# A change to a kernel

A Trainium2 kernel in Tile for eight cores. Each change is traced through the code before it is run; then its result is given, and at the end why.

## The inputs

From the reference program:

~~~python
kernel_name = 'mk_prb_d1_jaxref_r4_321df6'
_drawn_inputs = setup_float32
def setup_float32(seed: int=0):
    np.random.seed(seed)
    _w = jnp.asarray
    def _L0_attn_setup():
        import jax, jax.numpy as jnp
        import numpy as np
        NUM_HEADS = 16
        ROPE_BASE = 10000.0
        def _rotate_half(x):
            half = x.shape[-1] // 2
            x1, x2 = (x[..., :half], x[..., half:])
            return jnp.concatenate((-x2, x1), axis=-1)
        def _rope_cos_sin(seq_len, dim, dtype):
            inv_freq = 1.0 / ROPE_BASE ** (jnp.arange(0, dim, 2, dtype=jnp.float32) / dim)
            t = jnp.arange(seq_len, dtype=jnp.float32)
            freqs = jnp.einsum('i,j->ij', t, inv_freq)
            emb = jnp.concatenate((freqs, freqs), axis=-1)
            return (emb.astype(dtype), None)
        key = jax.random.key(0)
        k1, k2, k3 = jax.random.split(key, 3)
        B, S, D = (4, 256, 512)
        return {'hidden_states': jax.random.normal(k1, (B, S, D), dtype=jnp.float32), 'w_qkv': jax.random.normal(k2, (3 * D, D), dtype=jnp.float32) * 0.02, 'b_qkv': jax.random.normal(k3, (3 * D,), dtype=jnp.float32) * 0.02}
    _L0_attn_in = _L0_attn_setup()
    def _L0_ffn_setup():
        import jax, jax.numpy as jnp
        import numpy as np
        GROUP_SIZE = 64
        def ternary_quant(w_fp32, g=GROUP_SIZE):
            w = w_fp32.astype(jnp.bfloat16)
            w_g = w.reshape(-1, g)
            scale = jnp.clip(jnp.mean(jnp.abs(w_g), axis=-1, keepdims=True), 1e-08, None)
            q = jnp.clip(jnp.round(w_g / scale), -1, 1)
            w_hat = (q * scale).reshape(w.shape)
            return w + jax.lax.stop_gradient(w_hat - w)
        def rms_norm(x):
            eps = jnp.finfo(x.dtype).eps.astype(jnp.float32)
            xf = x.astype(jnp.float32)
            inv = jax.lax.rsqrt(jnp.mean(xf * xf, axis=-1, keepdims=True) + eps)
            return (xf * inv).astype(x.dtype)
        key = jax.random.key(0)
        k1, k2, k3 = jax.random.split(key, 3)
        B, S, D = (2, 512, 512)
        H = 4 * D
        x = jax.random.normal(k1, (B, S, D), dtype=jnp.float32).astype(jnp.bfloat16)
        w_gate_up = jax.random.normal(k2, (2 * H, D), dtype=jnp.float32) * 0.02
        w_proj = jax.random.normal(k3, (D, H), dtype=jnp.float32) * 0.02
        return {'x': x, 'w_gate_up': w_gate_up, 'w_proj': w_proj}
    _L0_ffn_in = _L0_ffn_setup()
    _d = {'L0_attn_hidden_states': _L0_attn_in['hidden_states'], 'L0_attn_w_qkv': _L0_attn_in['w_qkv'], 'L0_attn_b_qkv': _L0_attn_in['b_qkv'], 'L0_ffn_w_gate_up': _L0_ffn_in['w_gate_up'], 'L0_ffn_w_proj': _L0_ffn_in['w_proj']}
    _x0 = _d['L0_attn_hidden_states']
    _d['L0_attn_hidden_states'] = jax.random.normal(jax.random.fold_in(jax.random.key(0), 1), (1, 4096, 512), dtype=_x0.dtype)
    del _x0
    return _d
def setup_float32(seed=0):
    import zlib
    import numpy as np
    out = dict(_drawn_inputs(seed))
    spreads = {}
    factors = {'L0_attn_w_qkv': 2.983, 'L0_attn_b_qkv': 3.284}
    for name, (base, spread) in spreads.items():
        noise = np.random.default_rng([zlib.crc32(name.encode()), seed]).standard_normal(out[name].shape)
        drawn = base * np.exp(spread * noise) if base else spread * noise
        out[name] = jnp.asarray(drawn.astype(out[name].dtype))
    for name, factor in factors.items():
        out[name] = (out[name] * factor).astype(out[name].dtype)
    return out
def setup_inputs():
    return {k: jnp.asarray(v).astype(jnp.bfloat16) for k, v in setup_float32(0).items()}
~~~

## The kernel

This version passes the check below. Parts that the changes do not touch are left out, as marked.

~~~python
import math
import numpy as np
import concourse.bass as bass
from concourse import mybir
F32 = mybir.dt.float32
BF = mybir.dt.bfloat16
I32 = mybir.dt.int32
ALU = mybir.AluOpType
ACT = mybir.ActivationFunctionType
AX = mybir.AxisListType
ENG = mybir.EngineType
GROUPS = [list(range(8))]
EIGHT = ("core_a", "core_b", "hbm")
S, D, HD = 4096, 512, 32
SCALE = 1.0 / math.sqrt(HD)
TOP = 86.0
PAIR_LIMIT = (TOP / SCALE) ** 2 * 0.97
VS = 2.0 ** -20
L_LOW, L_HIGH, L_FLOOR = VS * math.exp(-50.0), VS * math.exp(TOP - 0.5), 1e-32
MAGIC = 12582912.0
LN_EPS = 1e-5
RMS_EPS = float(np.finfo(np.float32).eps)
# ... lines 23 to 29 left out
def rope_tables():
# ... lines 31 to 35 left out
    return np.tile(c, (4, 1)).astype(np.float32), np.tile(s, (4, 1)).astype(np.float32)
def kernel(tc, ins, outs):
# ... lines 38 to 47 left out
    bones_d = nc.inline_tensor(np.kron(np.eye(4), np.ones((32, 1))).astype(ml_dtypes.bfloat16), name="bones")
    PSUM = bass.MemoryType.PSUM
    with (
        tc.tile_pool(name="const", bufs=1) as cp,
        tc.tile_pool(name="work", bufs=2) as wk,
        tc.tile_pool(name="pp", bufs=6) as ppool,
        tc.tile_pool(name="psS", bufs=3, space=PSUM) as psS,
        tc.tile_pool(name="psV", bufs=1, space=PSUM) as psV,
        tc.tile_pool(name="psF", bufs=1, space=PSUM) as psF,
        tc.tile_pool(name="scratch", bufs=1, space=bass.MemoryType.DRAM) as dp,
    ):
        xT = [cp.tile([128, 8, 4, 128], BF, name=f"xT{i}") for i in range(4)]
        orecv = [xT[s // 2][:, 4 * (s % 2):4 * (s % 2) + 4].rearrange("p r k t -> p (r k t)").rearrange("p (r f) -> p r f", r=8)
                 for s in range(8)]
        wgu = cp.tile([128, 4, 8, 4, 128], BF, name="wgu")
        wp = cp.tile([128, 8, 2, 512], BF, name="wp")
        frecv = [cp.tile([128, 8, 64], BF, name=f"frecv{i}") for i in range(4)]
        fsend = [cp.tile([128, 8, 64], BF, name=f"fsend{i}") for i in range(4)]
        QK = cp.tile([128, S], BF, name="QK")
        KQ = cp.tile([128, S], BF, name="KQ")
        V = cp.tile([128, 32, 2, 33], BF, name="V")
        hT = cp.tile([128, 16, 512], BF, name="hT")
        xn, gu_raw, gu_q, guT = (hT[:, 4 * a:4 * a + 4, :] for a in range(4))
        mine = cp.tile([128, 4, 4, 128], BF, name="mine")
        xt = cp.tile([128, 4, 512], BF, name="xt")
        attn = cp.tile([128, 8, 256], BF, name="attn")
        qk_d = dp.tile([128, S], BF, name="qk_d")
        wp_raw = cp.tile([128, 4, 256], BF, name="wp_raw")
        wp_q = cp.tile([128, 4, 256], BF, name="wp_q")
        wpT = cp.tile([128, 2, 512], BF, name="wpT")
        ident = cp.tile([128, 128], BF, name="ident")
        bones = cp.tile([128, 4], BF, name="bones")
        wq_raw = cp.tile([128, 512], BF, name="wq_raw")
        wv_raw = cp.tile([64, 512], BF, name="wv_raw")
        wA = cp.tile([128, 4, 128], BF, name="wA")
        wV = cp.tile([128, 4, 64], BF, name="wV")
        bqk = cp.tile([128, 1], BF, name="bqk")
        bcol = cp.tile([128, 1], F32, name="bcol")
        bv = cp.tile([1, 64], BF, name="bv")
        bvrow = cp.tile([1, 512], BF, name="bvrow")
        mhalf = cp.tile([128, 4], F32, name="mhalf")
        cmask = cp.tile([128, 2, 128], F32, name="cmask")
        onesrow = cp.tile([1, 128], BF, name="onesrow")
        ones32 = cp.tile([128, 128], F32, name="ones32")
        ssacc = cp.tile([128, 512], F32, name="ssacc")
        rr = cp.tile([128, 4], F32, name="rr")
        rstd = cp.tile([128, 4], F32, name="rstd")
        kp = cp.tile([1, 2], F32, name="kp")
        run = cp.tile([1, 1], F32, name="run")
        lall = cp.tile([128, 64], F32, name="lall")
        gfin = cp.tile([128, 1], F32, name="gfin")
        cnt = cp.tile([128, 1], I32, name="cnt")
        order = tc.manual_schedule()
# ... lines 101 to 112 left out
        def load_cs(i):
            cs[i] = wk.tile([128, 2, 1024], BF, name="cs")
# ... lines 115 to 126 left out
        warm = cp.tile([1, 1], F32, name="warm")
# ... lines 128 to 137 left out
        with coll as cc:
            def gather(sem, dst, src, dst_tile):
                inc = cc.remote_dma_broadcast_einops(dst, src, remote_sem=cc.sems[sem], repeat="R p f -> S p R f")
                cc.wait_inc(cc.sems[sem], inc, acquire=[dst_tile])
            tq = psS.tile([128, 4, 128], BF, name="tq", tag="S")
            for kd in range(4):
                nc.tensor.transpose(tq[:, kd, :], wq_raw[:, 128 * kd:128 * kd + 128], ident[:])
            tv = psS.tile([128, 4, 64], BF, name="tv", tag="S")
# ... lines 146 to 150 left out
            def ln_stats(i):
                st = wk.tile([128, 6], F32, name="st")
                mv = wk.tile([128, 2], F32, name="mv", bufs=4)
                nc.vector.bn_stats(st[:], xt[:, i, :])
                nc.vector.bn_aggr(mv[:], st[:])
                nc.vector.tensor_scalar(mv[:, 1:2], mv[:, 1:2], LN_EPS, None, op0=ALU.add)
                nc.gpsimd.tensor_tensor(rstd[:, i:i + 1], mv[:, 1:2], mhalf[:, 0:1], op=ALU.pow)
                mvs.append(mv)
            def ln_apply(i):
                nc.vector.tensor_scalar(xn[:, i, :], xt[:, i, :], mvs[i][:, 0:1], rstd[:, i:i + 1],
                                        op0=ALU.subtract, op1=ALU.mult)
                tp = psS.tile([128, 4, 128], BF, name="tp", tag="S")
                for kd in range(4):
                    nc.tensor.transpose(tp[:, kd, :], xn[:, i, 128 * kd:128 * kd + 128], ident[:])
                nc.scalar.copy(mine[:, i, :, :], tp[:])
            def send_x(i):
                gather(i, xT[i][:].rearrange("p r k t -> p r (k t)"), mine[:, i, :, :].rearrange("p k t -> p (k t)"), xT[i][:])
            quant = {}
            def quant_a(key, raw, qt, n):
                g = n // 64
                src = raw.rearrange("p (g e) -> p g e", e=64)
                sc = cp.tile([128, g], F32, name=f"sc{key}")
                scb = cp.tile([128, g], BF, name=f"scb{key}")
                inv = cp.tile([128, g], F32, name=f"inv{key}")
                nc.vector.tensor_reduce(sc[:], src, axis=AX.X, op=ALU.add, apply_absolute_value=True)
                nc.vector.tensor_scalar(scb[:], sc[:], 1.0 / 64, 1e-8, op0=ALU.mult, op1=ALU.max)
                nc.vector.reciprocal(inv[:], scb[:])
                q = qt.rearrange("p (g e) -> p g e", e=64)
                nc.gpsimd.tensor_tensor(q, src, inv[:].unsqueeze(2).to_broadcast([128, g, 64]), op=ALU.mult)
                quant[key] = (qt, q, scb, g)
            def quant_b(key):
                qt, q, scb, g = quant[key]
                nc.vector.tensor_scalar(qt, qt, MAGIC, MAGIC, op0=ALU.add, op1=ALU.subtract)
                nc.vector.tensor_scalar(qt, qt, 1.0, -1.0, op0=ALU.min, op1=ALU.max)
                nc.gpsimd.tensor_tensor(q, q, scb[:].unsqueeze(2).to_broadcast([128, g, 64]), op=ALU.mult)
            def gu_send(m):
                tw = psF.tile([128, 4, 128], BF, name="tw", tag="F")
                for kd in range(4):
                    nc.tensor.transpose(tw[:, kd, :], gu_q[:, m, 128 * kd:128 * kd + 128], ident[:])
                dst = guT[:, m, :].rearrange("p (k t) -> p k t", k=4)
                nc.scalar.copy(dst, tw[:])
                gather(4 + m, wgu[:, m].rearrange("p r k t -> p r (k t)"), guT[:, m, :], wgu[:, m])
            def wp_send():
                for hb in range(2):
                    tw = psF.tile([128, 4, 128], BF, name="tw", tag="F")
                    for m in range(4):
                        nc.tensor.transpose(tw[:, m, :], wp_q[:, m, 128 * hb:128 * hb + 128], ident[:])
                    nc.vector.tensor_copy(wpT[:, hb, :], tw[:].rearrange("p m t -> p (m t)"))
                gather(8, wp[:].rearrange("p r k t -> p r (k t)"), wpT[:].rearrange("p k t -> p (k t)"), wp[:])
            raws, qbs, sqs, mxs, shs, t1s, qks = {}, {}, {}, {}, {}, {}, {}
            def qk_mm(j, pool, tag, on_act=False):
                i, r0 = j // 2, 4 * (j % 2)
                if j % 2 == 0:
                    qbs[i] = wk.tile([128, 1024], BF, name="qb")
                    sqs[i] = wk.tile([128, 1024], BF, name="sq", bufs=1)
                    shs[i] = wk.tile([128, 1024], BF, name="sh", bufs=1)
                    t1s[i] = wk.tile([128, 1024], BF, name="t1", bufs=1)
                    raws[i] = wk.tile([128, 1024], BF, name="raw")
                c = slice(512 * (j % 2), 512 * (j % 2) + 512)
                ps = pool.tile([128, 512], F32, name="ps", tag=tag)
                for kd in range(4):
                    nc.tensor.matmul(ps[:], wA[:, kd, :], xT[i][:, r0:r0 + 4, kd, :], start=kd == 0, stop=kd == 3)
                if on_act:
                    nc.scalar.activation(qbs[i][:, c], ps[:], ACT.Identity, bias=bcol[:, 0:1])
                    nc.scalar.activation(sqs[i][:, c], ps[:], ACT.Square, bias=bcol[:, 0:1])
                else:
                    nc.vector.tensor_scalar(qbs[i][:, c], ps[:], bcol[:, 0:1], None, op0=ALU.add)
            def square(i, c0, c1):
                nc.gpsimd.tensor_tensor(sqs[i][:, c0:c1], qbs[i][:, c0:c1], qbs[i][:, c0:c1], op=ALU.mult)
            def rope_cos(i, c0, c1, eng):
                eng.tensor_tensor(t1s[i][:, c0:c1], qbs[i][:, c0:c1], cs[i][:, 0, c0:c1], op=ALU.mult)
            def rope_sh(i, c0, c1):
                nc.vector.stream_shuffle(shs[i][:, c0:c1], qbs[i][:, c0:c1], [(a + 16) % 32 for a in range(32)])
            def rope_sin(i, c0, c1):
                nc.vector.tensor_tensor(shs[i][:, c0:c1], shs[i][:, c0:c1], cs[i][:, 1, c0:c1], op=ALU.mult)
            def rope_add(i, c0, c1):
                nc.vector.tensor_tensor(raws[i][:, c0:c1], t1s[i][:, c0:c1], shs[i][:, c0:c1], op=ALU.add)
                if c1 == 1024:
# ... lines 229 to 238 left out
            def v_chunk(i, pool, tag, on_act=False):
                ps = pool.tile([128, 8, 64], F32, name="ps", tag=tag)
                nc.tensor.matmul(ps[:].rearrange("p r f -> p (r f)"), onesrow[:], bvrow[:], start=True, stop=False, skip_group_check=True)
                for r in range(8):
                    for kd in range(4):
                        nc.tensor.matmul(ps[:, r, :], xT[i][:, r, kd, :], wV[:, kd, :], start=False, stop=kd == 3, skip_group_check=True)
                dst, src = V[:, 8 * i:8 * i + 8, :, 0:32], ps[:].rearrange("p r (h d) -> p r h d", h=2)
                if on_act:
                    nc.scalar.copy(dst, src)
                else:
                    nc.vector.tensor_copy(dst, src)
            gates = {}
            def norm1(j):
                ps = psF.tile([4, 512], F32, name="ps", tag="F")
                nc.tensor.matmul(ps[:], bones[:], sqs[j // 2][:, 512 * (j % 2):512 * (j % 2) + 512], start=True, stop=True)
                if j % 2 == 0:
                    mxs[j // 2] = wk.tile([4, 2, 4], BF, name="mx")
                nc.vector.tensor_reduce(mxs[j // 2][:, j % 2, :], ps[:].rearrange("p (b t) -> p b t", b=4), axis=AX.X, op=ALU.max)
            def norm2_ops(i):
                ps = psF.tile([1, 4, 8], F32, name="ps", tag="F")
                q = wk.tile([1, 2, 8], F32, name="row")
                k1, k2, k3, k4 = (wk.tile([1, 2, 9], F32, name=f"kp{a}") for a in range(4))
                pr = wk.tile([1, 2, 8], F32, name="pr")
                rm = wk.tile([1, 1], F32, name="rm")
                gt = wk.tile([1, 1], BF, name="gt")
                gates[i] = gt
                def shift(dst, src, n):
                    def f():
                        nc.vector.tensor_copy(dst[:, :, 0:n], src[:, :, 0:n])
                        nc.vector.tensor_tensor(dst[:, :, n:9], src[:, :, n:9], src[:, :, 0:9 - n], op=ALU.max)
                    return f
                def start():
                    for g in range(4):
                        nc.tensor.matmul(ps[:, g, :], ident[0:4, g:g + 1], mxs[i][:].rearrange("p c b -> p (c b)"), start=True, stop=True)
                    nc.vector.tensor_copy(k1[:, :, 1:9], ps[:, 2:4, :])
                    nc.vector.tensor_copy(k1[:, :, 0], kp[:])
                    nc.vector.tensor_copy(q[:], ps[:, 0:2, :])
                def last():
                    nc.vector.tensor_copy(kp[:], k1[:, :, 8])
                    nc.vector.tensor_tensor(run[:], run[:], rm[:], op=ALU.max)
                    nc.vector.tensor_scalar(gt[:], run[:], PAIR_LIMIT, None, op0=ALU.is_le)
                def prod():
                    nc.vector.tensor_tensor(pr[:], q[:], k1[:, :, 0:8], op=ALU.mult)
                    nc.vector.tensor_reduce(rm[:], pr[:].rearrange("p h b -> p (h b)"), axis=AX.X, op=ALU.max)
                return [start, shift(k2, k1, 1), shift(k3, k2, 2), shift(k4, k3, 4), shift(k1, k4, 8), prod, last]
            def norm2(i):
                for f in norm2_ops(i):
                    f()
            gbs = {}
            def norm3(i):
                ps = psF.tile([128, 1], F32, name="ps", tag="F")
                nc.tensor.matmul(ps[:], onesrow[:], gates[i][:], start=True, stop=True)
                gb = wk.tile([128, 1], F32, name="gb")
                nc.vector.tensor_copy(gb[:], ps[:])
                gbs[i] = gb
            def gate_qk(i, c0, c1, eng):
                sl = slice(1024 * i + c0, 1024 * i + c1)
                nc.vector.tensor_scalar(QK[:, sl], raws[i][:, c0:c1], gbs[i][:], None, op0=ALU.mult)
                swap(sl, eng)
            gates_m1 = {}
            def ffn_gate(k):
                m, r = k // 4, k % 4
                ps = psF.tile([128, 512], F32, name="ps", tag="F")
                for kd in range(4):
                    nc.tensor.matmul(ps[:], wgu[:, m, r, kd, :], mine[:, :, kd, :], start=kd == 0, stop=kd == 3)
                gc = wk.tile([128, 512], F32, name="gc")
                nc.vector.tensor_copy(gc[:], ps[:])
                gates_m1[k] = gc
            def ffn_act(k):
                gc = gates_m1[k]
                th = wk.tile([128, 512], F32, name="th")
                nc.scalar.activation(th[:], gc[:], ACT.Tanh, scale=0.5)
                m1 = th
                nc.vector.scalar_tensor_tensor(m1[:], th[:], 1.0, gc[:], op0=ALU.add, op1=ALU.mult)
                gates_m1[k] = m1
            def ffn_up(k):
                m, r = k // 4, k % 4
                hi = 4 * r + m
                ps = psF.tile([128, 512], F32, name="ps", tag="F")
                for kd in range(4):
                    nc.tensor.matmul(ps[:], wgu[:, m, 4 + r, kd, :], mine[:, :, kd, :], start=kd == 0, stop=kd == 3)
                nc.vector.scalar_tensor_tensor(hT[:, hi, :], gates_m1[k][:], 0.5, ps[:], op0=ALU.mult, op1=ALU.mult)
                if k == 0:
                    nc.gpsimd.tensor_tensor(ssacc[:], hT[:, hi, :], hT[:, hi, :], op=ALU.mult)
                else:
                    hsq = wk.tile([128, 512], F32, name="hsq")
                    nc.gpsimd.tensor_tensor(hsq[:], hT[:, hi, :], hT[:, hi, :], op=ALU.mult)
                    nc.gpsimd.tensor_tensor(ssacc[:], ssacc[:], hsq[:], op=ALU.add)
            def ffn_ss():
                ps = psF.tile([128, 4], F32, name="ps", tag="F")
                for tt in range(4):
                    nc.tensor.matmul(ps[:, tt:tt + 1], ssacc[:, 128 * tt:128 * tt + 128], ones32[:, 0:1], start=True, stop=True)
                ssm = wk.tile([128, 4], F32, name="ssm")
                nc.vector.tensor_scalar(ssm[:], ps[:], 1.0 / 2048, RMS_EPS, op0=ALU.mult, op1=ALU.add)
                nc.gpsimd.tensor_tensor(rr[:], ssm[:], mhalf[:], op=ALU.pow)
            proj_ps = {}
            def ffn_proj(tt, part):
                if part == 0:
                    proj_ps[tt] = psF.tile([128, 512], F32, name="ps", tag="F")
                ps = proj_ps[tt]
                for m in range(4 * part, 4 * part + 4):
                    nc.tensor.matmul(ps[:], hT[:, m, 128 * tt:128 * tt + 128], wp[:, m // 2, m % 2, :], start=m == 0, stop=m == 15)
                if part == 3:
                    nc.vector.scalar_tensor_tensor(fsend[tt][:], ps[:].rearrange("p (s f) -> p s f", s=8), rr[:, tt:tt + 1],
                                                   xt[:, tt, :].rearrange("p (s f) -> p s f", s=8), op0=ALU.mult, op1=ALU.add)
                    inc = cc.remote_dma_broadcast_einops(frecv[tt][:], fsend[tt][:], remote_sem=cc.sems[9 + tt], rearrange="R p S f -> S p R f")
                    cc.wait_inc(cc.sems[9 + tt], inc, acquire=[frecv[tt][:]])
            units = []
            for s in range(8):
# ... lines 348 to 352 left out
            def segs(u):
                s, kind, kb = u
                if kind in ("full", "A"):
                    return [(kb, 0, 0)]
                if kind == "B":
                    return [(kb, 1, 0), (kb + 2, 3, 384)]
                return [(kb, 2, 0)]
            def scores(ns, after_first=None):
                tiles = {}
                for n in ns:
                    u = units[n]
                    s = u[0]
                    g = 64 * (n % 2)
                    kt, qt = (KQ, QK) if g == 0 else (QK, KQ)
                    ps = psS.tile([128, 2, 512], F32, name="sc", tag="S")
                    tiles[n] = ps
                    for h in range(2):
                        p0 = g + 32 * h
                        for kb, qb, col in segs(u):
                            w = 128 * (4 - qb)
                            nc.tensor.matmul(ps[:, h, col:col + w], kt[p0:p0 + 32, 128 * kb:128 * kb + 128],
                                             qt[p0:p0 + 32, 512 * s + 128 * qb:512 * s + 512],
                                             start=True, stop=True, tile_position=(p0, 0))
                for n in ns:
                    u = units[n]
                    ps = tiles[n]
                    if u[1] != "full":
                        for kb, qb, col in segs(u):
                            blk = ps[:, :, col:col + 128]
                            nc.vector.scalar_tensor_tensor(blk, blk, TOP / SCALE, cmask[:], op0=ALU.min, op1=ALU.add)
                    P = ppool.tile([128, 2, 512], BF, name="P")
                    w = 256 if u[1] == "C" else 512
                    nc.scalar.activation(P[:, :, 0:w], ps[:, :, 0:w], ACT.Exp, scale=SCALE)
                    probs[n] = P
                    if after_first is not None:
                        after_first()
                        after_first = None
            acc = {}
            def pv(n):
                u = units[n]
                s = u[0]
                P = probs.pop(n)
                first = s not in acc
                if first:
                    acc[s] = psV.tile([128, 4, 2, 33], F32, name="acc")
                a = acc[s]
                done = n == last[s]
                for kb, qb0, col in segs(u):
                    for h in range(2):
                        for qb in range(qb0, 4):
                            c = col + 128 * (qb - qb0)
                            nc.tensor.matmul(a[:, qb, h, :], P[:, h, c:c + 128], V[:, kb, h, :],
                                             start=first, stop=(done and h == 1 and qb == 3), skip_group_check=True)
                            first = False
                if s == 7 and u[1] == "C":
                    nc.vector.tensor_copy(lall[:, 56:64].rearrange("p (q h) -> p q h", q=4), a[:, :, :, 32])
                if done:
                    av = wk.tile([128, 4, 2, 33], F32, name="av")
                    nc.vector.tensor_copy(av[:], a[:])
                    l = av[:, :, :, 32]
                    if s < 7:
                        nc.vector.tensor_copy(lall[:, 8 * s:8 * s + 8].rearrange("p (q h) -> p q h", q=4), l)
                    rl = wk.tile([128, 4, 2, 1], F32, name="rl")
                    nc.vector.tensor_scalar(rl[:, :, :, 0], l, L_FLOOR, None, op0=ALU.max)
                    nc.vector.reciprocal(rl[:], rl[:])
                    if s == 7:
                        nc.vector.tensor_scalar(rl[:], rl[:], gfin[:], None, op0=ALU.mult)
                    nc.vector.tensor_tensor(attn[:, s, :].rearrange("p (q h d) -> p q h d", q=4, h=2), av[:, :, :, 0:32],
                                            rl[:].to_broadcast([128, 4, 2, 32]), op=ALU.mult)
            def flag():
                lm = wk.tile([128, 2], F32, name="lm")
                nc.vector.tensor_reduce(lm[:, 0:1], lall[:], axis=AX.X, op=ALU.min)
                nc.vector.tensor_reduce(lm[:, 1:2], lall[:], axis=AX.X, op=ALU.max)
                nc.vector.tensor_scalar(lm[:, 0:1], lm[:, 0:1], L_LOW, None, op0=ALU.is_lt)
                nc.vector.tensor_scalar(lm[:, 1:2], lm[:, 1:2], L_HIGH, None, op0=ALU.is_gt)
                nv = wk.tile([1, 1], F32, name="nv")
                nc.vector.tensor_scalar(nv[:], run[:], PAIR_LIMIT, None, op0=ALU.is_gt)
                ps = psF.tile([128, 1], F32, name="ps", tag="F")
                nc.tensor.matmul(ps[:], ones32[:], lm[:, 0:1], start=True, stop=False)
                nc.tensor.matmul(ps[:], ones32[:], lm[:, 1:2], start=False, stop=False)
                nc.tensor.matmul(ps[:], ones32[0:1, :], nv[:], start=False, stop=True)
                nc.vector.tensor_copy(cnt[:], ps[:])
                nc.vector.tensor_scalar(gfin[:], ps[:], 0.5, None, op0=ALU.is_lt)
            def safe_path():
                qa = hT[0:32].rearrange("p (h a) b -> p h (a b)", h=2)
                ka = wp[0:32].rearrange("p (h a) k b -> p h (a k b)", h=2)
                flat = wgu[:].rearrange("p m r k t -> p (m r k t)")
                sc = flat[:, 0:8192].bitcast(F32)
                P = flat[:, 8192:12288]
                PT = flat[:, 12288:16384].rearrange("p (k t) -> p k t", k=32)
                for h in range(2):
                    nc.sync.dma_start(out=qa[:, h, :], in_=qk_d[32 * h:32 * h + 32, :])
                    nc.sync.dma_start(out=ka[:, h, :], in_=qk_d[64 + 32 * h:96 + 32 * h, :])
                kidx = mine[:].rearrange("p i k t -> p (i k t)").bitcast(F32)
                mk = xt[:].rearrange("p i c -> p (i c)").bitcast(F32)
                qidx = wk.tile([128, 4], F32, name="qidx", bufs=1)
                nc.gpsimd.iota(kidx, pattern=[[1, 1024]], base=0, channel_multiplier=0, allow_small_or_imprecise_dtypes=True)
                nc.gpsimd.iota(qidx[:], pattern=[[-1024, 4]], base=0, channel_multiplier=1, allow_small_or_imprecise_dtypes=True)
                av_ = attn[:].rearrange("p s f -> p (s f)")
                with tc.For_i(0, 32, 1) as qb:
                    for h in range(2):
                        p0 = 32 * h
                        for c in range(4):
                            ps = psS.tile([128, 2, 512], F32, name="sc", tag="S")
                            for e in range(2):
                                k0 = 1024 * c + 512 * e
                                nc.tensor.matmul(ps[:, e, :], qa[:, h, bass.ds(qb * 128, 128)], ka[:, h, k0:k0 + 512], start=True, stop=True)
                            nc.vector.tensor_scalar(mk, kidx, qidx[:, c:c + 1], -1e30, op0=ALU.is_gt, op1=ALU.mult)
                            nc.vector.scalar_tensor_tensor(sc[:, 1024 * c:1024 * c + 1024], ps[:].rearrange("p e f -> p (e f)"), SCALE,
                                                           mk, op0=ALU.mult, op1=ALU.add)
                        mxr = wk.tile([128, 1], F32, name="mxr")
                        nc.vector.tensor_reduce(mxr[:], sc, axis=AX.X, op=ALU.max)
                        nc.vector.tensor_scalar(mxr[:], mxr[:], -1.0, None, op0=ALU.mult)
                        nc.scalar.activation(P, sc, ACT.Exp, bias=mxr[:])
                        for c in range(4):
                            tp = psS.tile([128, 8, 128], BF, name="tp", tag="S")
                            for e in range(8):
                                nc.tensor.transpose(tp[:, e, :], P[:, 1024 * c + 128 * e:1024 * c + 128 * e + 128], ident[:])
                            nc.vector.tensor_copy(PT[:, 8 * c:8 * c + 8, :], tp[:])
                        o = psF.tile([128, 33], F32, name="o", tag="F")
                        for k in range(32):
                            nc.tensor.matmul(o[:], PT[:, k, :], V[:, k, h, :], start=k == 0, stop=k == 31)
                        rl = wk.tile([128, 1], F32, name="rlf")
                        nc.vector.reciprocal(rl[:], o[:, 32:33])
                        nc.vector.tensor_scalar(av_[:, bass.ds(qb * 64 + p0, 32)], o[:, 0:32], rl[:], None, op0=ALU.mult)
                    nc.vector.tensor_scalar(qidx[:], qidx[:], 128.0, None, op0=ALU.add)
                nc.vector.tensor_tensor(frecv[3][:, 4:8, :], frecv[3][:, 4:8, :], attn[:, 7, :].rearrange("p (q f) -> p q f", q=4), op=ALU.add)
            def finish(s):
                i, r0 = s // 2, 4 * (s % 2)
                fin = wk.tile([128, 256], BF, name="fin", bufs=5)
                nc.vector.tensor_tensor(fin[:].rearrange("p (q f) -> p q f", q=4), attn[:, s, :].rearrange("p (q f) -> p q f", q=4),
                                        frecv[i][:, r0:r0 + 4, :], op=ALU.add)
                gather(12 + 1 + s, orecv[s], fin[:], orecv[s])
# ... lines 486 to 491 left out
            scratch = psS.tile([128, 512], F32, name="scratch", tag="S")
            def qa_(m):
                quant_a(f"g{m}", gu_raw[:, m, :], gu_q[:, m, :], 512)
# ... lines 495 to 504 left out
            nc.vector.tensor_scalar(bvrow[:].rearrange("p (r f) -> p r f", r=8), bv[:].unsqueeze(1).to_broadcast([1, 8, 64]), VS, None, op0=ALU.mult)
# ... lines 506 to 515 left out
            qk_mm(0, psS, "S", True)
            qk_mm(1, psS, "S", True)
# ... lines 518 to 520 left out
            v_chunk(0, psS, "S", True)
# ... lines 522 to 537 left out
            scores([0, 1])
            gate_qk(0, 512, 1024, nc.vector)
            qk_mm(2, psF, "F")
            scores([2])
            square(1, 0, 512)
            qk_mm(3, psF, "F")
# ... lines 544 to 552 left out
            def step1():
                v_chunk(1, psF, "F")
                quant_b("g1")
                rope_sin(1, 0, 1024)
                qa_(2)
# ... lines 558 to 574 left out
            def qk_pair(i, part):
                if part == 0:
                    qk_mm(2 * i, psF, "F")
                    square(i, 0, 512)
                else:
                    qk_mm(2 * i + 1, psF, "F")
                    square(i, 512, 1024)
                    rope_sh(i, 0, 1024)
                    rope_cos(i, 0, 1024, nc.vector)
# ... lines 584 to 591 left out
            for tok in (["f"] * 3 + ["q4", "q5", "v2"] + ["f"] * 7 + ["q6", "q7", "v3"] + ["f"] * 6 + ["ss"]
# ... lines 593 to 596 left out
                elif tok[0] == "v":
                    seq.append(("v", int(tok[1]), lambda i=int(tok[1]): v_chunk(i, psF, "F")))
# ... lines 599 to 631 left out
            for b, ns in enumerate(pairs, start=1):
                if pend_act is not None:
                    scores(ns, lambda k=pend_act: ffn_act(k))
                    pend_act = None
                else:
                    scores(ns)
                for f in aux.get(b, []):
                    f()
# ... lines 640 to 644 left out
                if b in main:
                    kind, j, f = main[b]
                    f()
                    if kind == "gate":
                        pend_act = j
# ... lines 650 to 656 left out
                if checked and sent < 7:
# ... lines 658 to 672 left out
~~~

## The check

Each version is built for the chip and then run in the instruction-level simulator with its race detector on. The run must end, and the outputs must be finite and agree with the reference within bounds. A version can fail by a data race, a semaphore race, a deadlock, NaN or inf, wrong values, a read of memory that it has not written, or a refusal by the build. The simulator fills memory that was never written with NaN and refuses most reads of bytes that still belong to an earlier tile. Tile gives a tile its slot at its first write; tiles of one tag take their slots in the order in which the code first writes them, while other ready work may be reordered; a deadlock over slots is found when the kernel is built.

## Change 1, to the kernel above

~~~diff
--- before.py
+++ after.py
@@ -84,7 +84,7 @@
         bqk = cp.tile([128, 1], BF, name="bqk")
         bcol = cp.tile([128, 1], F32, name="bcol")
         bv = cp.tile([1, 64], BF, name="bv")
-        bvrow = cp.tile([1, 512], BF, name="bvrow")
+        bvrow = cp.tile([1, 256], BF, name="bvrow")
         mhalf = cp.tile([128, 4], F32, name="mhalf")
         cmask = cp.tile([128, 2, 128], F32, name="cmask")
         onesrow = cp.tile([1, 128], BF, name="onesrow")
@@ -97,6 +97,23 @@
         lall = cp.tile([128, 64], F32, name="lall")
         gfin = cp.tile([128, 1], F32, name="gfin")
         cnt = cp.tile([128, 1], I32, name="cnt")
+        fbank = psF.tile([128, 2, 256], F32, name="fbank")
+        turn = [0]
+        class Half:
+            def __init__(self, shape, dt):
+                turn[0] ^= 1
+                v = fbank[:, turn[0], :]
+                if dt is BF:
+                    v = v.bitcast(BF)
+                n = 1
+                for a in shape[1:]:
+                    n *= a
+                v = v[0:shape[0], 0:n]
+                if len(shape) == 3:
+                    v = v.rearrange("p (a b) -> p a b", a=shape[1])
+                self.ap = v
+            def __getitem__(self, key):
+                return self.ap[key]
         order = tc.manual_schedule()
         order.__enter__()
         pid = nc.sync.partition_id()
@@ -184,7 +201,7 @@
                 nc.vector.tensor_scalar(qt, qt, 1.0, -1.0, op0=ALU.min, op1=ALU.max)
                 nc.gpsimd.tensor_tensor(q, q, scb[:].unsqueeze(2).to_broadcast([128, g, 64]), op=ALU.mult)
             def gu_send(m):
-                tw = psF.tile([128, 4, 128], BF, name="tw", tag="F")
+                tw = Half([128, 4, 128], BF)
                 for kd in range(4):
                     nc.tensor.transpose(tw[:, kd, :], gu_q[:, m, 128 * kd:128 * kd + 128], ident[:])
                 dst = guT[:, m, :].rearrange("p (k t) -> p k t", k=4)
@@ -192,13 +209,13 @@
                 gather(4 + m, wgu[:, m].rearrange("p r k t -> p r (k t)"), guT[:, m, :], wgu[:, m])
             def wp_send():
                 for hb in range(2):
-                    tw = psF.tile([128, 4, 128], BF, name="tw", tag="F")
+                    tw = Half([128, 4, 128], BF)
                     for m in range(4):
                         nc.tensor.transpose(tw[:, m, :], wp_q[:, m, 128 * hb:128 * hb + 128], ident[:])
                     nc.vector.tensor_copy(wpT[:, hb, :], tw[:].rearrange("p m t -> p (m t)"))
                 gather(8, wp[:].rearrange("p r k t -> p r (k t)"), wpT[:].rearrange("p k t -> p (k t)"), wp[:])
             raws, qbs, sqs, mxs, shs, t1s, qks = {}, {}, {}, {}, {}, {}, {}
-            def qk_mm(j, pool, tag, on_act=False):
+            def qk_mm(j, on_act=False):
                 i, r0 = j // 2, 4 * (j % 2)
                 if j % 2 == 0:
                     qbs[i] = wk.tile([128, 1024], BF, name="qb")
@@ -207,14 +224,21 @@
                     t1s[i] = wk.tile([128, 1024], BF, name="t1", bufs=1)
                     raws[i] = wk.tile([128, 1024], BF, name="raw")
                 c = slice(512 * (j % 2), 512 * (j % 2) + 512)
-                ps = pool.tile([128, 512], F32, name="ps", tag=tag)
-                for kd in range(4):
-                    nc.tensor.matmul(ps[:], wA[:, kd, :], xT[i][:, r0:r0 + 4, kd, :], start=kd == 0, stop=kd == 3)
                 if on_act:
+                    ps = psS.tile([128, 512], F32, name="ps", tag="S")
+                    for kd in range(4):
+                        nc.tensor.matmul(ps[:], wA[:, kd, :], xT[i][:, r0:r0 + 4, kd, :], start=kd == 0, stop=kd == 3)
                     nc.scalar.activation(qbs[i][:, c], ps[:], ACT.Identity, bias=bcol[:, 0:1])
                     nc.scalar.activation(sqs[i][:, c], ps[:], ACT.Square, bias=bcol[:, 0:1])
-                else:
-                    nc.vector.tensor_scalar(qbs[i][:, c], ps[:], bcol[:, 0:1], None, op0=ALU.add)
+                    return
+                for e in range(2):
+                    ps = Half([128, 256], F32)
+                    for kd in range(4):
+                        nc.tensor.matmul(ps[:], wA[:, kd, :], xT[i][:, r0 + 2 * e:r0 + 2 * e + 2, kd, :], start=kd == 0, stop=kd == 3)
+                    c0 = 512 * (j % 2) + 256 * e
+                    nc.vector.tensor_scalar(qbs[i][:, c0:c0 + 256], ps[:], bcol[:, 0:1], None, op0=ALU.add)
+                    if e == 0:
+                        yield
             def square(i, c0, c1):
                 nc.gpsimd.tensor_tensor(sqs[i][:, c0:c1], qbs[i][:, c0:c1], qbs[i][:, c0:c1], op=ALU.mult)
             def rope_cos(i, c0, c1, eng):
@@ -236,26 +260,35 @@
                 else:
                     eng.tensor_copy(KQ[0:64, sl], QK[64:128, sl])
                     eng.tensor_copy(KQ[64:128, sl], QK[0:64, sl])
-            def v_chunk(i, pool, tag, on_act=False):
-                ps = pool.tile([128, 8, 64], F32, name="ps", tag=tag)
-                nc.tensor.matmul(ps[:].rearrange("p r f -> p (r f)"), onesrow[:], bvrow[:], start=True, stop=False, skip_group_check=True)
-                for r in range(8):
-                    for kd in range(4):
-                        nc.tensor.matmul(ps[:, r, :], xT[i][:, r, kd, :], wV[:, kd, :], start=False, stop=kd == 3, skip_group_check=True)
-                dst, src = V[:, 8 * i:8 * i + 8, :, 0:32], ps[:].rearrange("p r (h d) -> p r h d", h=2)
-                if on_act:
-                    nc.scalar.copy(dst, src)
-                else:
-                    nc.vector.tensor_copy(dst, src)
+            def v_chunk(i, on_act=False):
+                for e in range(2):
+                    if on_act:
+                        ps = psS.tile([128, 4, 64], F32, name="ps", tag="S")
+                    else:
+                        ps = Half([128, 4, 64], F32)
+                    nc.tensor.matmul(ps[:].rearrange("p r f -> p (r f)"), onesrow[:], bvrow[:], start=True, stop=False, skip_group_check=True)
+                    for r in range(4):
+                        for kd in range(4):
+                            nc.tensor.matmul(ps[:, r, :], xT[i][:, 4 * e + r, kd, :], wV[:, kd, :], start=False, stop=kd == 3, skip_group_check=True)
+                    dst = V[:, 8 * i + 4 * e:8 * i + 4 * e + 4, :, 0:32]
+                    src = ps[:].rearrange("p r (h d) -> p r h d", h=2)
+                    if on_act:
+                        nc.scalar.copy(dst, src)
+                    else:
+                        nc.vector.tensor_copy(dst, src)
+                    if e == 0:
+                        yield
             gates = {}
             def norm1(j):
-                ps = psF.tile([4, 512], F32, name="ps", tag="F")
-                nc.tensor.matmul(ps[:], bones[:], sqs[j // 2][:, 512 * (j % 2):512 * (j % 2) + 512], start=True, stop=True)
                 if j % 2 == 0:
                     mxs[j // 2] = wk.tile([4, 2, 4], BF, name="mx")
-                nc.vector.tensor_reduce(mxs[j // 2][:, j % 2, :], ps[:].rearrange("p (b t) -> p b t", b=4), axis=AX.X, op=ALU.max)
+                for e in range(2):
+                    ps = Half([4, 256], F32)
+                    c0 = 512 * (j % 2) + 256 * e
+                    nc.tensor.matmul(ps[:], bones[:], sqs[j // 2][:, c0:c0 + 256], start=True, stop=True)
+                    nc.vector.tensor_reduce(mxs[j // 2][:, j % 2, 2 * e:2 * e + 2], ps[:].rearrange("p (b t) -> p b t", b=2), axis=AX.X, op=ALU.max)
             def norm2_ops(i):
-                ps = psF.tile([1, 4, 8], F32, name="ps", tag="F")
+                ps = Half([1, 4, 8], F32)
                 q = wk.tile([1, 2, 8], F32, name="row")
                 k1, k2, k3, k4 = (wk.tile([1, 2, 9], F32, name=f"kp{a}") for a in range(4))
                 pr = wk.tile([1, 2, 8], F32, name="pr")
@@ -286,7 +319,7 @@
                     f()
             gbs = {}
             def norm3(i):
-                ps = psF.tile([128, 1], F32, name="ps", tag="F")
+                ps = Half([128, 1], F32)
                 nc.tensor.matmul(ps[:], onesrow[:], gates[i][:], start=True, stop=True)
                 gb = wk.tile([128, 1], F32, name="gb")
                 nc.vector.tensor_copy(gb[:], ps[:])
@@ -298,11 +331,14 @@
             gates_m1 = {}
             def ffn_gate(k):
                 m, r = k // 4, k % 4
-                ps = psF.tile([128, 512], F32, name="ps", tag="F")
-                for kd in range(4):
-                    nc.tensor.matmul(ps[:], wgu[:, m, r, kd, :], mine[:, :, kd, :], start=kd == 0, stop=kd == 3)
                 gc = wk.tile([128, 512], F32, name="gc")
-                nc.vector.tensor_copy(gc[:], ps[:])
+                for e in range(2):
+                    ps = Half([128, 256], F32)
+                    for kd in range(4):
+                        nc.tensor.matmul(ps[:], wgu[:, m, r, kd, :], mine[:, 2 * e:2 * e + 2, kd, :], start=kd == 0, stop=kd == 3)
+                    nc.vector.tensor_copy(gc[:, 256 * e:256 * e + 256], ps[:])
+                    if e == 0:
+                        yield
                 gates_m1[k] = gc
             def ffn_act(k):
                 gc = gates_m1[k]
@@ -314,10 +350,14 @@
             def ffn_up(k):
                 m, r = k // 4, k % 4
                 hi = 4 * r + m
-                ps = psF.tile([128, 512], F32, name="ps", tag="F")
-                for kd in range(4):
-                    nc.tensor.matmul(ps[:], wgu[:, m, 4 + r, kd, :], mine[:, :, kd, :], start=kd == 0, stop=kd == 3)
-                nc.vector.scalar_tensor_tensor(hT[:, hi, :], gates_m1[k][:], 0.5, ps[:], op0=ALU.mult, op1=ALU.mult)
+                for e in range(2):
+                    ps = Half([128, 256], F32)
+                    for kd in range(4):
+                        nc.tensor.matmul(ps[:], wgu[:, m, 4 + r, kd, :], mine[:, 2 * e:2 * e + 2, kd, :], start=kd == 0, stop=kd == 3)
+                    c = slice(256 * e, 256 * e + 256)
+                    nc.vector.scalar_tensor_tensor(hT[:, hi, c], gates_m1[k][:, c], 0.5, ps[:], op0=ALU.mult, op1=ALU.mult)
+                    if e == 0:
+                        yield
                 if k == 0:
                     nc.gpsimd.tensor_tensor(ssacc[:], hT[:, hi, :], hT[:, hi, :], op=ALU.mult)
                 else:
@@ -325,22 +365,29 @@
                     nc.gpsimd.tensor_tensor(hsq[:], hT[:, hi, :], hT[:, hi, :], op=ALU.mult)
                     nc.gpsimd.tensor_tensor(ssacc[:], ssacc[:], hsq[:], op=ALU.add)
             def ffn_ss():
-                ps = psF.tile([128, 4], F32, name="ps", tag="F")
+                ps = Half([128, 4], F32)
                 for tt in range(4):
                     nc.tensor.matmul(ps[:, tt:tt + 1], ssacc[:, 128 * tt:128 * tt + 128], ones32[:, 0:1], start=True, stop=True)
                 ssm = wk.tile([128, 4], F32, name="ssm")
                 nc.vector.tensor_scalar(ssm[:], ps[:], 1.0 / 2048, RMS_EPS, op0=ALU.mult, op1=ALU.add)
                 nc.gpsimd.tensor_tensor(rr[:], ssm[:], mhalf[:], op=ALU.pow)
+                yield
             proj_ps = {}
             def ffn_proj(tt, part):
-                if part == 0:
-                    proj_ps[tt] = psF.tile([128, 512], F32, name="ps", tag="F")
-                ps = proj_ps[tt]
-                for m in range(4 * part, 4 * part + 4):
-                    nc.tensor.matmul(ps[:], hT[:, m, 128 * tt:128 * tt + 128], wp[:, m // 2, m % 2, :], start=m == 0, stop=m == 15)
+                for q in range(2):
+                    e, m0 = part // 2, 8 * (part % 2) + 4 * q
+                    if m0 == 0:
+                        proj_ps[tt] = Half([128, 256], F32)
+                    ps = proj_ps[tt]
+                    for m in range(m0, m0 + 4):
+                        nc.tensor.matmul(ps[:], hT[:, m, 128 * tt:128 * tt + 128], wp[:, m // 2, m % 2, 256 * e:256 * e + 256],
+                                         start=m == 0, stop=m == 15)
+                    if q == 0:
+                        yield
+                if part % 2:
+                    nc.vector.scalar_tensor_tensor(fsend[tt][:, 4 * e:4 * e + 4, :], ps[:].rearrange("p (s f) -> p s f", s=4), rr[:, tt:tt + 1],
+                                                   xt[:, tt, 256 * e:256 * e + 256].rearrange("p (s f) -> p s f", s=4), op0=ALU.mult, op1=ALU.add)
                 if part == 3:
-                    nc.vector.scalar_tensor_tensor(fsend[tt][:], ps[:].rearrange("p (s f) -> p s f", s=8), rr[:, tt:tt + 1],
-                                                   xt[:, tt, :].rearrange("p (s f) -> p s f", s=8), op0=ALU.mult, op1=ALU.add)
                     inc = cc.remote_dma_broadcast_einops(frecv[tt][:], fsend[tt][:], remote_sem=cc.sems[9 + tt], rearrange="R p S f -> S p R f")
                     cc.wait_inc(cc.sems[9 + tt], inc, acquire=[frecv[tt][:]])
             units = []
@@ -357,7 +404,7 @@
                 if kind == "B":
                     return [(kb, 1, 0), (kb + 2, 3, 384)]
                 return [(kb, 2, 0)]
-            def scores(ns, after_first=None):
+            def scores(ns):
                 tiles = {}
                 for n in ns:
                     u = units[n]
@@ -375,13 +422,15 @@
                                              start=True, stop=True, tile_position=(p0, 0))
                 for n in ns:
                     u = units[n]
-                    ps = tiles[n]
                     if u[1] != "full":
                         for kb, qb, col in segs(u):
-                            blk = ps[:, :, col:col + 128]
+                            blk = tiles[n][:, :, col:col + 128]
                             nc.vector.scalar_tensor_tensor(blk, blk, TOP / SCALE, cmask[:], op0=ALU.min, op1=ALU.add)
+                return tiles
+            def exps(tiles, after_first=None):
+                for n, ps in tiles.items():
                     P = ppool.tile([128, 2, 512], BF, name="P")
-                    w = 256 if u[1] == "C" else 512
+                    w = 256 if units[n][1] == "C" else 512
                     nc.scalar.activation(P[:, :, 0:w], ps[:, :, 0:w], ACT.Exp, scale=SCALE)
                     probs[n] = P
                     if after_first is not None:
@@ -427,7 +476,7 @@
                 nc.vector.tensor_scalar(lm[:, 1:2], lm[:, 1:2], L_HIGH, None, op0=ALU.is_gt)
                 nv = wk.tile([1, 1], F32, name="nv")
                 nc.vector.tensor_scalar(nv[:], run[:], PAIR_LIMIT, None, op0=ALU.is_gt)
-                ps = psF.tile([128, 1], F32, name="ps", tag="F")
+                ps = Half([128, 1], F32)
                 nc.tensor.matmul(ps[:], ones32[:], lm[:, 0:1], start=True, stop=False)
                 nc.tensor.matmul(ps[:], ones32[:], lm[:, 1:2], start=False, stop=False)
                 nc.tensor.matmul(ps[:], ones32[0:1, :], nv[:], start=False, stop=True)
@@ -469,7 +518,7 @@
                             for e in range(8):
                                 nc.tensor.transpose(tp[:, e, :], P[:, 1024 * c + 128 * e:1024 * c + 128 * e + 128], ident[:])
                             nc.vector.tensor_copy(PT[:, 8 * c:8 * c + 8, :], tp[:])
-                        o = psF.tile([128, 33], F32, name="o", tag="F")
+                        o = Half([128, 33], F32)
                         for k in range(32):
                             nc.tensor.matmul(o[:], PT[:, k, :], V[:, k, h, :], start=k == 0, stop=k == 31)
                         rl = wk.tile([128, 1], F32, name="rlf")
@@ -489,6 +538,9 @@
                         r = 512 * s + 128 * qb
                         nc.sync.dma_start(out=out[0, r:r + 128, :].rearrange("p (r f) -> p r f", r=8),
                                           in_=orecv[s][:, :, 64 * qb:64 * qb + 64])
+            def drain(g):
+                for _ in g:
+                    pass
             scratch = psS.tile([128, 512], F32, name="scratch", tag="S")
             def qa_(m):
                 quant_a(f"g{m}", gu_raw[:, m, :], gu_q[:, m, :], 512)
@@ -502,7 +554,7 @@
             ln_stats(3)
             ln_apply(2)
             nc.vector.tensor_copy(bcol[:], bqk[:])
-            nc.vector.tensor_scalar(bvrow[:].rearrange("p (r f) -> p r f", r=8), bv[:].unsqueeze(1).to_broadcast([1, 8, 64]), VS, None, op0=ALU.mult)
+            nc.vector.tensor_scalar(bvrow[:].rearrange("p (r f) -> p r f", r=4), bv[:].unsqueeze(1).to_broadcast([1, 4, 64]), VS, None, op0=ALU.mult)
             ln_apply(3)
             send_x(2)
             for _ in range(8):
@@ -513,12 +565,12 @@
             nc.gpsimd.affine_select(out=cmask[:], in_=cmask[:], pattern=[[0, 2], [1, 128]], compare_op=ALU.is_ge,
                                     fill=-1.0e5, base=0, channel_multiplier=-1)
             qa_(0)
-            qk_mm(0, psS, "S", True)
-            qk_mm(1, psS, "S", True)
+            drain(qk_mm(0, True))
+            drain(qk_mm(1, True))
             rope_cos(0, 0, 512, nc.gpsimd)
             norm1(0)
             norm1(1)
-            v_chunk(0, psS, "S", True)
+            drain(v_chunk(0, True))
             rope_sh(0, 0, 512)
             rope_sh(0, 512, 1024)
             quant_b("g0")
@@ -535,12 +587,12 @@
             gu_send(0)
             norm3(0)
             gate_qk(0, 0, 512, nc.vector)
-            scores([0, 1])
+            exps(scores([0, 1]))
             gate_qk(0, 512, 1024, nc.vector)
-            qk_mm(2, psF, "F")
-            scores([2])
+            drain(qk_mm(2))
+            exps(scores([2]))
             square(1, 0, 512)
-            qk_mm(3, psF, "F")
+            drain(qk_mm(3))
             rope_sh(1, 0, 512)
             rope_cos(1, 0, 512, nc.vector)
             square(1, 512, 1024)
@@ -551,7 +603,7 @@
             pv(0)
             pv(1)
             def step1():
-                v_chunk(1, psF, "F")
+                drain(v_chunk(1))
                 quant_b("g1")
                 rope_sin(1, 0, 1024)
                 qa_(2)
@@ -573,11 +625,10 @@
             aux = {}
             seq = []
             def qk_pair(i, part):
+                yield from qk_mm(2 * i + part)
                 if part == 0:
-                    qk_mm(2 * i, psF, "F")
                     square(i, 0, 512)
                 else:
-                    qk_mm(2 * i + 1, psF, "F")
                     square(i, 512, 1024)
                     rope_sh(i, 0, 1024)
                     rope_cos(i, 0, 1024, nc.vector)
@@ -595,7 +646,7 @@
                     j = int(tok[1])
                     seq.append(("qk", j, lambda j=j: qk_pair(j // 2, j % 2)))
                 elif tok[0] == "v":
-                    seq.append(("v", int(tok[1]), lambda i=int(tok[1]): v_chunk(i, psF, "F")))
+                    seq.append(("v", int(tok[1]), lambda i=int(tok[1]): v_chunk(i)))
                 elif tok == "f":
                     k = sum(1 for e in seq if e[0] == "gate")
                     seq.append(("gate", k, lambda k=k: ffn_gate(k)))
@@ -629,24 +680,27 @@
             stored = 0
             pend_act = None
             flag_b = None
+            tiles = scores(pairs[0])
             for b, ns in enumerate(pairs, start=1):
-                if pend_act is not None:
-                    scores(ns, lambda k=pend_act: ffn_act(k))
-                    pend_act = None
-                else:
-                    scores(ns)
-                for f in aux.get(b, []):
-                    f()
+                exps(tiles, pend_act)
+                pend_act = None
                 for n in queue:
                     pv(n)
                     if units[n][0] == 7 and units[n][1] == "C":
                         flag_b = max(b + 1, end_main)
                 queue = ns
-                if b in main:
-                    kind, j, f = main[b]
+                for f in aux.get(b, []):
                     f()
+                kind, j, f = main.get(b, (None, None, None))
+                if f is not None:
+                    g = f()
+                    next(g)
+                if b < len(pairs):
+                    tiles = scores(pairs[b])
+                if f is not None:
+                    drain(g)
                     if kind == "gate":
-                        pend_act = j
+                        pend_act = lambda j=j: ffn_act(j)
                 if flag_b == b:
                     flag()
                 if not checked and flag_b is not None and b > flag_b and b >= end_main:
~~~

### Trace

1. Hunks in order.
 - `bvrow` shrinks to 256 columns.
 - `fbank` [128,2,256] F32 is added in psF, and `Half` hands out alternating 1 KiB halves of it.
 - `gu_send`, `wp_send`, `norm1`, `norm2_ops`, `norm3`, `flag` and `o` in `safe_path` move from tag "F" to `Half`.
 - `qk_mm`, `v_chunk`, `ffn_gate`, `ffn_up`, `ffn_ss` and `ffn_proj` become generators, most of them working in two column halves.
 - `scores` splits into `scores` and `exps`.
 - `drain` is added and call sites change.
 - The main loop computes scores one pair ahead, puts `pv` before aux, and splits main around `scores`.

2. PSUM space. `fbank` is 2*256*4 = 2048 bytes, one bank. psS is 3 slots of [128,2,512] F32, 4096 bytes each, so 6 banks; psV has 4*2*33*4 = 1056 bytes, 1 bank. 6+1+1 = 8. Every printed tag "F" tile is replaced, so psF holds only the `fbank` tag.

3. `Half` shapes. For `[128,4,128]` BF, `fbank[:, t, :].bitcast(BF)` gives 512 columns, n = 512, then a=4, b=128: exactly 1024 bytes. `[1,4,8]` gives n=32, a=4. `[4,256]`, `[128,1]` and `[128,33]` stay 2-D. `[128,4,64]` gives n=256. The transposes write bf16 through a bf16 view, in aligned even runs, so each element lands at its own address. `tw[:]` and `ps[:, g, :]` index an AP, which is sliceable.

4. Do two halves of one bank collide? PE writes half 1 while VectorE or ScalarE may read half 0. The Trainium skill's PSUM page makes any such overlap in a bank and quadrant an error, different columns included. Here all halves belong to the one tile `fbank`, and Tile serializes any same-bank pair of two engines within a tensor. So PE's `e=1` matmul waits for the `e=0` VectorE read. Two PE writes have queue order; the exception is different row tiles. Half users contract from partition 0 (K=128, `ident[0:4]`, `onesrow`, `ones32[0:1]`), and the `tile_position=(p0, 0)` matmuls write psS. No pair is left unordered.

5. Does a `start=True` in one half destroy an open group in the other? The clear covers the whole 2 KiB bank, so this matters wherever a group stays open across other code. In `qk_mm`, `ffn_gate` and `ffn_up` the four kd matmuls finish and are read before `yield`. In `v_chunk` the bias and 16 matmuls finish before `yield`. In `ffn_ss` each column is a single matmul. Clearing bits leaves finished data intact.

6. `ffn_proj` is the open one. Part 0 runs m 0..3, yields, then 4..7; part 1 runs 8..11, yields, then 12..15 with stop at 15; parts 2 and 3 repeat for e=1. Between `next(g)` and `drain(g)` only `scores` runs, on psS. Between part 0 and part 1 the next iteration runs `exps`, `pv` (psV), and aux. Could aux hold a norm or a send there? In the passing version proj held the sole psF slot from part 0 to part 3; a different tag F first write in that span would wait for a release behind later matmuls on PE. That version builds, and aux's contents are untouched by the printed diff, so no such user falls in the span. `flag` has `max(b + 1, end_main)`, and runs after `drain(g)`. The group survives.

7. `ffn_proj` arithmetic. Part 0: e=0, m0=0 then 4; `m0 == 0` takes a half once. Part 1: m0=8, 12, same half; then `fsend[:, 0:4, :]` from 256 columns, s=4, f=64, against `xt[:, tt, 0:256]`. Part 2 takes the other half. Part 3 writes `fsend[:, 4:8, :]`, then broadcasts. `rr` is read at part 1, earlier than before, but `ffn_ss` precedes proj in seq. All of `fsend` is written before the send.

8. Other indices. `qk_mm` j=5, e=1: r0=4, rhs rows 6:8, 256 columns, destination 768:1024. `v_chunk(3)`, e=1: xT rows 4..7, V blocks 28..31. `bvrow` is filled as r=4 by 64 = 256 and read by a 256-column output. `norm1` e=1 writes blocks 2:4 from b=2, t=128. `ffn_gate` e=1 takes `mine[:, 2:4]`, columns 256..511. All bytes are covered.

9. Generators not exhausted? The printed direct calls use `drain`. `qk_pair` uses `yield from`; a `v` entry returns a generator; `ffn_ss` has a trailing `yield`, so `next(g)` does not raise; `ffn_proj` yields at q==0. With on_act, `qk_mm` returns inside `drain`. The lines placing ss and proj into seq and seq into `main` are partly omitted; the printed kinds are all generators.

10. Scores one pair ahead: does any operand arrive late? Earlier, scores(pairs[b]) followed aux[b] and main[b]; now it follows aux[b] and half of main[b]. Main's second halves write, among others, qb, sq, t1, sh, V, gc, hT, ssacc and fsend, none of which `scores` reads; QK and KQ come from `gate_qk` and `swap`. `gate_pair` is omitted, and the printed seq kinds do not include it. `pv` uses V, and it comes in the following iteration.

11. `pv` before aux[b]: does aux feed it? It needs V and P. P comes from `exps` of the previous trip. V chunks 2 and 3 come through main, drained a trip earlier. `step1` writes chunk 1; where it is called is omitted, and the printed lines do not show a unit needing chunk 1 beforehand.

12. Slots of S. Trip 1: two tiles from `scores(pairs[0])`, `exps` reads them, then `scores(pairs[1])` takes the third and the first released slot. The exps are earlier on ACT than the waiting matmul's needs, so no cycle. `ffn_act` is invoked once after the first exp, on a `gc` recorded when the gate's drain ended.

13. `safe_path` within the loop: two score tiles may now be live across it, as they are written before and read after. That leaves one S slot. Its `sc` and `tp` tiles are each written, read, then dead before the next is written, so one slot serves all. `o` is a `Half` chosen at trace time, h=0 and h=1 taking different halves; its 32 accumulating matmuls finish before the next. The call site is omitted.

14. Weighing. No fault was found in the printed lines. The riskiest new access is the proj half left open across trips in a shared bank; it is closed by the passing version's single psF slot over the same span and by `flag_b = max(b + 1, end_main)`. Next comes live score tiles over the conditional path, with one slot left. The forecast is a pass, with residual doubt from omitted scheduling lines.

Verdict before the run: it passes the check (chance of passing: 77 in 100).

### Result

The version deadlocked.

~~~text
concourse.bass_interp.DeadlockException: Deadlock detected!
Tile sc_3094 (needed by I-3074, BassTileConditionalBlock from kernel.py::709) is waiting for a slot of tag 'S' of pool 'psS' (bufs=3); only 2 of that tag's slots are held (by sc_3054, sc_3057), but this control-flow block can't start until as many are free as its body uses.
If the tiles on a line above must be live at the same time, raise bufs= for their tag or give some of them another tag.
Core 0, ins I-3295, InstTensorTensor from kernel.py::532 deadlocked waiting for instruction I-3291, InstTensorScalarPtr from kernel.py::526 to complete in instruction I-3295
Core 0, ins I-3295, InstTensorTensor from kernel.py::532 deadlocked waiting for instruction I-3192, InstTensorScalarPtr from kernel.py::526 to complete in instruction I-3295
Core 0, ins I-3295, InstTensorTensor from kernel.py::532 deadlocked waiting for instruction I-3074, BassTileConditionalBlock from kernel.py::709 to start in instruction I-3295
Core 0, ins I-3296, InstRemoteDMABroadcastHostgenTriggerAnt from kernel.py::157 deadlocked waiting for instruction I-3295, InstTensorTensor from kernel.py::532 to complete in instruction I-3296
Core 0, ins I-3296, InstRemoteDMABroadcastHostgenTriggerAnt from kernel.py::157 deadlocked waiting for instruction I-3074, BassTileConditionalBlock from kernel.py::709 to start in instruction I-3296
Core 0, ins I-3297, InstRemoteWaitInc from kernel.py::158 deadlocked waiting for instruction I-3296, InstRemoteDMABroadcastHostgenTriggerAnt from kernel.py::157 to complete in instruction I-3297
Core 0, ins I-3299, InstActivation from kernel.py::434 deadlocked waiting for instruction I-3074, BassTileConditionalBlock from kernel.py::709 to start in instruction I-3299
Core 0, ins I-3301, InstActivation from kernel.py::434 deadlocked waiting for instruction I-3299, InstActivation from kernel.py::434 to start in instruction I-3301
[cut]
~~~

## Trying a fix

The block I-3074 cannot start: its body's `sc_3094` wants tag 'S', and `sc_3054` and `sc_3057` hold two of the three slots. This block must find free at once every slot its body uses; step 13 assumed one was enough. The two holders are likely the pair from `tiles = scores(pairs[b])`, whose `exps` comes only in the next trip, behind the block. The activations I-3299 and I-3301 indeed wait, directly or through each other, for I-3074, while I-3074 needs the slots those reads release. The printed condition on `checked` and `flag_b` likely guards the call of `safe_path`. The repair has to leave no score tile live across that trip's block while keeping the lookahead elsewhere. More slots would exceed the eight banks, so that one pair's scores move behind the block. The message is cut.

~~~diff
--- before.py
+++ after.py
@@ -683,4 +683,6 @@
             tiles = scores(pairs[0])
             for b, ns in enumerate(pairs, start=1):
+                if tiles is None:
+                    tiles = scores(ns)
                 exps(tiles, pend_act)
                 pend_act = None
@@ -696,5 +698,7 @@
                     g = f()
                     next(g)
-                if b < len(pairs):
+                check_now = not checked and flag_b is not None and b > flag_b and b >= end_main
+                tiles = None
+                if b < len(pairs) and not check_now:
                     tiles = scores(pairs[b])
                 if f is not None:
~~~

On the check trip the current pair's exps precede the block and no newer pair exists, so all three S slots can come free. `flag_b` cannot change between the early test and the printed one, since only the earlier `pv` loop sets it. The postponed scores read QK and KQ, which `safe_path` does not write. PSUM stays at eight banks. Remaining risk: the left-out call site, and a fault in the shared bank `fbank` that the deadlock hid. Chance of passing: 82 in 100.

The patched version passed the check.

The patched version passed, which bears out the cause and the guess that the left-out call of `safe_path` stands under the printed condition; it was not run on a chip. The patch cures the fault for the check. It gives up the one-pair lookahead on the check trip only. Moving the conditional ahead of `tiles = scores(pairs[b])` is another place to mend; no run tested either hunk alone.

## Why change 1 failed

The rule comes from the message: a control-flow block "can't start until as many are free as its body uses". Inside `tc.manual_schedule()`, where a block keeps its place and each engine its written order, a tile written before such a block and last read after it therefore withholds its slot for good if the block needs it. Before the change, `scores` held its own `ACT.Exp`, so every score tile written ahead of the block had its last reader ahead of the block.

On a chip. The build stops while the instructions are being ordered, so no program exists and nothing reaches a chip.

The trace in hindsight. Step 13 went wrong. It saw the exact situation, "two score tiles may now be live across it" and "That leaves one S slot", then closed it with "one slot serves all". That assumes the block takes slots one tile at a time as its body runs, which no line supports; the block is scheduled as one unit.

The same step had the reader's position right, "written before and read after", but did not draw the consequence: the release lies behind the block and cannot supply the slots that the block waits for. The printed order shows this: `tiles = scores(pairs[b])`, then `if not checked and flag_b is not None`. Step 12 counted slots for trip 1 only, not for the trip of the check.

Step 14 ranked this risk second but kept the unfounded closure. The patched version kept the shared bank `fbank`, which step 14 ranked first, and passed.

To carry over. When a change moves a tile's write ahead of a control-flow block or its last read behind one, as software pipelining across a loop trip can, check each such block that falls between the write and the last read: before it starts, the free slots of that tag must cover all the slots (at most `bufs`) that the block's body has still to take, not just one at a time.
